# A change to a kernel

A Trainium2 kernel in Tile for eight cores. Each change is traced through the code before it is run; then its result is given, and at the end why.

## The reference

~~~python
import numpy as np
import jax
import jax.numpy as jnp
def _softmax(x, axis=-1):
    return jax.nn.softmax(x, axis=axis)
def _gelu(x):
    return jax.nn.gelu(x, approximate=True)
def _silu(x):
    return jax.nn.silu(x)
def _sigmoid(x):
    return jax.nn.sigmoid(x)
def _layernorm(x, axis=-1, eps=1e-05):
    m = jnp.mean(x, axis=axis, keepdims=True)
    v = jnp.var(x, axis=axis, keepdims=True)
    return (x - m) / jnp.sqrt(v + eps)
def _scatter_add(tgt, idx, src, axis=0):
    return tgt.at[idx].add(src)
def _segment_sum(src, seg, n):
    return jax.ops.segment_sum(src, seg, n)
kernel_name = 'mk_rec_standalone_d1_rec_r8_078547'
def setup_float32(seed: int=0):
    np.random.seed(seed)
    _w = jnp.asarray
    def _rec_inputs():
        import jax
        import jax.numpy as jnp
        _rk = jax.random.key(0)
        r_inputs = -4.11716e-05 + 1 * jax.random.normal(jax.random.fold_in(_rk, 1), (2048, 64, 256), jnp.float32)
        return r_inputs
    r_inputs = _rec_inputs()
    def _L0_rec_setup():
        import jax, jax.numpy as jnp
        import numpy as np
        B, N, D = (1024, 64, 256)
        key = jax.random.key(0)
        inputs = jax.random.normal(key, (B, N, D), dtype=jnp.float32)
        return {'inputs': inputs}
    _L0_rec_all = _L0_rec_setup()
    _L0_rec_in = {k: v for k, v in _L0_rec_all.items() if k in ()}
    del _L0_rec_all
    return {'r_inputs': r_inputs}
def reference_float32(r_inputs):
    import jax
    import jax.numpy as jnp
    def _L0_rec_ref(inputs):
        import jax, jax.numpy as jnp
        import numpy as np
        B, N, D = (1024, 64, 256)
        Z = jnp.einsum('bnd,bmd->bnm', inputs, inputs)
        n = inputs.shape[1]
        li, lj = jnp.tril_indices(n, k=-1)
        return Z[:, li, lj]
    y = _L0_rec_ref(r_inputs)
    return y
_drawn_inputs = setup_float32
def setup_float32(seed=0):
    import zlib
    import numpy as np
    out = dict(_drawn_inputs(seed))
    spreads = {}
    factors = {}
    for name, (base, spread) in spreads.items():
        noise = np.random.default_rng([zlib.crc32(name.encode()), seed]).standard_normal(out[name].shape)
        drawn = base * np.exp(spread * noise) if base else spread * noise
        out[name] = jnp.asarray(drawn.astype(out[name].dtype))
    for name, factor in factors.items():
        out[name] = (out[name] * factor).astype(out[name].dtype)
    return out
def setup_inputs():
    return {k: jnp.asarray(v).astype(jnp.bfloat16) for k, v in setup_float32(0).items()}
def reference(**inputs):
    out = reference_float32(**{k: v.astype(jnp.float32) for k, v in inputs.items()})
    return jax.tree.map(lambda v: v.astype(jnp.bfloat16), out)
~~~

## The kernel

This version passes the check below.

~~~python
import numpy as np
from concourse import mybir
import concourse.bass as bass
from concourse.ordered_engine_set import OrderedEngineSet
from concourse.libnrt import PhysicalAddress, get_dma_mask_from_physical, logical_to_physical_core_id
BF = mybir.dt.bfloat16
F32 = mybir.dt.float32
SP = mybir.EngineType.SP
PE = mybir.EngineType.PE
POOL = mybir.EngineType.Pool
NB = 9
NU = 2 * NB
LONE = NU - 1
OWN_U = 8
OWN_B = OWN_U // 2
OWN0 = 112 * LONE + 16
PARTS = [(2 * k, 2 * k + 2, 0, 112) for k in range(5)] + [(10, 11, 0, 112), (11, 12, 0, 112)]
PARTS += [(12, 14, 64, 112), (12, 14, 0, 64), (14, 16, 64, 112), (14, 15, 0, 64), (15, 16, 0, 64)]
PARTS += [(16, 17, 64, 112), (17, 18, 96, 112), (16, 17, 0, 64)]
RING = 6
FILL = 12
AHEAD = 4
EDGES = [0, 276, 861, 1431, 2016]
HSEG = 195
HORD = [2, 0, 1]
CW = 3 * HSEG
def input_shard_spec():
    return {}
def _segments():
    segs = [[] for _ in range(4)]
    for i in range(1, 64):
        o = i * (i - 1) // 2
        j = 0
        while j < i:
            cg = max(c for c in range(4) if EDGES[c] <= o + j)
            h, e0 = divmod(o + j - EDGES[cg], HSEG)
            e = min(i, EDGES[cg] + (h + 1) * HSEG - o, EDGES[cg + 1] - o)
            segs[cg].append((cg, h, e0, i, j, e))
            j = e
    for t in segs:
        t.sort(key=lambda v: HORD.index(v[1]))
    order, busy = [], [0.0] * 4
    while any(segs):
        cg = min((c for c in range(4) if segs[c]), key=lambda c: busy[c])
        v = segs[cg].pop(0)
        busy[cg] += max(25.0, 2 * (v[5] - v[4]) * 0.52)
        order.append(v)
    last = [max(n for n, v in enumerate(order) if v[1] == h) for h in range(3)]
    return order, last
def _part(u, rank):
    slot = 16 * (7 - rank)
    return next(i for i, (u0, u1, p0, p1) in enumerate(PARTS) if u0 <= u < u1 and p0 <= slot < p1)
def _row(u):
    return 112 * u - 96 * (u == LONE)
def _phys(arm, rank):
    return logical_to_physical_core_id(arm.logical - arm.logical % 8 + rank, arm.node_id_4, trn_type="TRN2")
def _split(mask, n):
    bits = [b for b in range(16) if mask >> b & 1]
    per = len(bits) // n
    return [sum(1 << b for b in bits[i * per : (i + 1) * per]) for i in range(n)]
def kernel(tc, ins, outs):
    nc = tc.nc
    x, out = ins["r_inputs"], outs[0]
    order, last_of = _segments()
    perm = [(n % 2) * 32 + n // 2 for n in range(64)]
    sel_np = np.zeros((128, 2, 64), np.float32)
    for c in range(2):
        for j in range(64):
            sel_np[c * 64 + perm[j], c, j] = 1.0
    sel_dram = nc.inline_tensor(sel_np.reshape(128, 128).astype(mybir.dt.np(BF)))
    pid = nc.sync.partition_id()
    others = pid != 0
    is0 = pid == 0
    is1 = pid == 1
    one = nc.tensor.partition_id() == 1
    blocks, zlast = one + NB, one + (NB + 1)
    aone = nc.scalar.partition_id() == 1
    with (
        tc.sbuf_pool(name="sb", bufs=1) as sb,
        tc.psum_pool(name="ps", bufs=1) as ps,
    ):
        sel = sb.tile([128, 2, 64], BF, name="sel")
        X = [sb.tile([128, 4, 512], BF, name=f"X{k}") for k in range(RING)]
        XT = [sb.tile([128, 4, 4, 2, 32, 2], BF, name=f"XT{k}") for k in range(2)]
        zs = sb.tile([128, 64, 2, 2, 4], BF, name="zs")
        ot = [sb.tile([128, 2, CW], BF, name=f"ot{k}") for k in range(NB)]
        land = [sb.tile([112, 2, 2016], BF, name=f"land{k}") for k in range(NB)]
        junk = sb.tile([128, 4], BF, name="junk")
        warm = sb.tile([128, 512], BF, name="warm")
        pg = [ps.tile([128, 4, 8, 64], F32, name=f"pg{k}") for k in range(2)]
        po = pg[1][:, 0:3].rearrange("p h (c e) m -> p h c (e m)", c=2)
        xl = [tc.alloc_semaphore(f"xl{j}") for j in range(2 * NU)]
        gsem, psem, osem = (tc.alloc_semaphore(n) for n in ("gsem", "psem", "osem"))
        tready = [[tc.alloc_semaphore(f"tready{h}{s}") for s in range(2)] for h in range(2)]
        zready = [tc.alloc_semaphore(f"zready{h}") for h in range(2)]
        vsem = tc.alloc_semaphore("vsem")
        asem = tc.alloc_semaphore("asem")
        wsem = tc.alloc_semaphore("wsem")
        ssem = tc.alloc_semaphore("ssem")
        done = {(osem, k + 2): [ot[k]] for k in range(NB - 1)}
        done[(osem, NB + 2)] = [ot[NB - 1], sel, zs, warm, junk] + pg + X + XT
        with tc.tile_critical(done=done):
            nc.scalar.dma_start(out=sel[:].rearrange("p c j -> p (c j)"), in_=sel_dram[:]).then_inc(ssem, 16)
            nc.vector.memset(warm[:], 1.0).then_inc(wsem, 1)
            nc.vector.memset(pg[1][:, 0:3], 0.0).then_inc(vsem, NB)
            nc.vector.memset(junk[:, 0:1], 0.0).then_inc(zready[1], 1)
            nc.vector.memset(junk[:, 1:2], 0.0).then_inc(osem, 1)
            vpid = nc.vector.partition_id()
            full, vone = (vpid != 0) * 16, vpid == 1
            def transpose(u, count):
                for s2 in range(2):
                    nc.vector.wait_ge(xl[2 * u + s2], count)
                    if u >= 2:
                        nc.vector.wait_ge(gsem, 2 * (u - 2) + s2 + 1)
                    tin = X[u % RING][:].rearrange("p (c s) (h b e) -> p s c h b e", s=2, h=2, b=4)
                    tout = XT[u % 2][:].rearrange("p b (c s) h r e -> p s c h b (r e)", s=2)
                    nc.vector.transpose(tout[:, s2].bitcast(F32), tin[:, s2].bitcast(F32)).then_inc(tready[u % 2][s2], 1)
            def evacuate(copy, h, g0, g1):
                return copy(zs[:, :, h, :, g0:g1].rearrange("p m s g -> p g s m"), pg[h][:, g0:g1, 0:2, :])
            for u in range(LONE):
                transpose(u, 16 if u < OWN_U else full)
            for k in (NB - 2, NB - 1):
                if k == NB - 1:
                    nc.vector.wait_ge(gsem, 4 * NB - 2)
                    evacuate(nc.vector.tensor_copy, 0, 2, 4).then_inc(vsem, 1)
                    with nc.vector.If(vone):
                        transpose(LONE, 16)
                        nc.vector.wait_ge(gsem, 4 * NB)
                        evacuate(nc.vector.tensor_copy, 1, 2, 4).then_inc(vsem, 1)
                nc.vector.wait_ge(psem, 3 * k + 2)
                cp = nc.vector.tensor_copy(
                    ot[k][:, :, HSEG * HORD[1] : HSEG * HORD[1] + HSEG], po[:, HORD[1], :, 0:HSEG]
                )
                if k == NB - 2:
                    nc.vector.wait_ge(asem, 1)
                    cp = nc.vector.memset(junk[:, 3:4], 0.0)
                cp.then_inc(osem, 1)
            def gram(half, s2):
                t = XT[half]
                for st in range(8):
                    cb, par = divmod(st, 2)
                    for c in range(2):
                        for g in range(4):
                            a = t[32 * g : 32 * g + 32, cb, 2 * c + s2, :, :, par].rearrange("p h r -> p (h r)")
                            mm = nc.tensor.matmul(
                                pg[half][64 * c : 64 * c + 64, g, s2, :], a, a,
                                start=(st == 0), stop=(st == 7),
                            )
                mm.then_inc(gsem, 1)
            def rows():
                for n, (cg, h, o, a, j0, j1) in enumerate(order):
                    mm = nc.tensor.matmul(
                        po[32 * cg : 32 * cg + 16, h, :, o : o + j1 - j0],
                        zs[:, perm[a]].rearrange("p a b c -> p (a b c)"),
                        sel[:, :, j0:j1],
                        start=True, stop=True,
                    )
                    if n in last_of:
                        mm.then_inc(psem, 1)
            nc.tensor.wait_ge(wsem, 1)
            for _ in range(FILL):
                nc.tensor.matmul(pg[0][:, 0], warm[:, 0:128], warm[:], start=True, stop=True)
            with nc.Fori(0, 2, engines=OrderedEngineSet([PE]), head_slot={PE: 0}) as turn, nc.tensor.If(turn > 0):
                nc.tensor.wait_ge(ssem, 16)
                with nc.tensor.Fori(1, NB + 1) as j:
                    nc.tensor.wait_ge(zready[0], j)
                    nc.tensor.wait_ge(tready[0][0], j)
                    gram(0, 0)
                    with nc.tensor.If(j > 1):
                        nc.tensor.wait_ge(zready[1], j)
                        nc.tensor.wait_ge(vsem, j)
                        rows()
                    nc.tensor.wait_ge(tready[0][1], j)
                    gram(0, 1)
                    with nc.tensor.If(j < blocks):
                        nc.tensor.matmul(pg[1][:, 3], warm[:, 0:128], warm[:], start=True, stop=True)
                        nc.tensor.wait_ge(osem, j)
                        for s2 in range(2):
                            nc.tensor.wait_ge(tready[1][s2], j)
                            gram(1, s2)
            nc.tensor.wait_ge(zready[1], zlast)
            nc.tensor.wait_ge(vsem, zlast)
            rows()
            nc.scalar.wait_ge(wsem, 1)
            nc.scalar.copy(junk[:, 2:3], warm[:, 0:1]).then_inc(zready[0], 1)
            for k in range(NB):
                if k < NB - 1:
                    for h in range(2):
                        nc.scalar.wait_ge(gsem, 4 * k + 2 * h + 2)
                        evacuate(nc.scalar.copy, h, 0, 4).then_inc(zready[h], 1)
                else:
                    nc.scalar.wait_ge(gsem, 4 * NB - 2)
                    evacuate(nc.scalar.copy, 0, 0, 2).then_inc(zready[1], 1)
                    with nc.scalar.If(aone):
                        nc.scalar.wait_ge(gsem, 4 * NB)
                        evacuate(nc.scalar.copy, 1, 0, 2).then_inc(zready[1], 1)
                for n, h in enumerate(HORD):
                    if k >= NB - 2 and n == 1:
                        continue
                    nc.scalar.wait_ge(psem, 3 * k + n + 1)
                    cp = nc.scalar.copy(ot[k][:, :, HSEG * h : HSEG * h + HSEG], po[:, h, :, 0:HSEG])
                cp.then_inc(asem if k == NB - 2 else osem, 1)
            def load(u, rows, flag):
                for s2 in range(2):
                    n = 2 * u + s2
                    if u >= RING:
                        nc.sync.wait_ge(tready[u % 2][s2], ((u - RING) // 2 + 1) * flag)
                    if n >= AHEAD:
                        nc.sync.wait_ge(xl[n - AHEAD], 16 * flag)
                    half = rows[:, 4 * s2 : 4 * s2 + 4].rearrange("c g (r h) d -> (g r) c (h d)", h=2)
                    dst = X[u % RING][:].rearrange("p (c s) f -> s p c f", s=2)
                    nc.sync.dma_start(out=dst[s2], in_=half).then_inc(xl[n], 16)
            with nc.sync.If(others):
                for u in range(LONE):
                    load(u, x[bass.ds((7 - pid) * 16 + _row(u), 16)].rearrange("(c b) a d -> c b a d", b=8), others)
                with nc.sync.If(is1):
                    r = _row(LONE) + 96
                    load(LONE, x[r : r + 16].rearrange("(c b) a d -> c b a d", b=8), is1)
            with nc.sync.If(is0):
                for u in range(OWN_U):
                    k, h = divmod(u, 2)
                    rows = x[OWN0 + 32 * k : OWN0 + 32 * k + 32].rearrange("(c b) a d -> c b a d", b=16)
                    load(u, rows[:, 8 * h : 8 * h + 8], is0)
        with tc.collective(
            replica_groups=[list(range(8))], sems=len(PARTS), shared_outs=[l[:] for l in land]
        ) as cc:
            for arm in tc.SwitchCoreId([POOL]):
                rank = arm.logical % 8
                to = _phys(arm, 0)
                pa = PhysicalAddress.from_phys(to)
                if rank == 0:
                    cc.wait_entry_barrier(synchronizes=[])
                    bits = [get_dma_mask_from_physical(_phys(arm, r), to).bit_count() for r in range(8)]
                    for sem, (u0, u1, p0, p1) in zip(cc.sems, PARTS):
                        n = (u1 - u0) * sum(bits[r] for r in range(1, 8) if p0 <= 16 * (7 - r) < p1)
                        cc.wait_inc(sem, n, acquire=[land[u0 // 2][p0:p1, u0 % 2 : u0 % 2 + u1 - u0]])
                    continue
                masks = _split(get_dma_mask_from_physical(_phys(arm, rank), to), 8)
                for u in range(NU if rank == 1 else LONE):
                    k, h = divmod(u, 2)
                    tr = []
                    for t, m in enumerate(masks):
                        c, p = divmod(2 * t, 8)
                        d = 16 * (7 - rank) + 8 * c + p
                        dst = land[k][d : d + 2, h]
                        sem = cc.sems[_part(u, rank)].sem
                        pieces = []
                        for cg in range(4):
                            e0, e1 = EDGES[cg : cg + 2]
                            q = 32 * cg + 8 * h + p
                            to_row = bass.Dst(dst[:, e0:e1], rid=pa.rid, pnc=pa.pnc, write_sem=sem)
                            pieces.append(([ot[k][q : q + 2, c, 0 : e1 - e0]], [to_row]))
                        tr.append(bass.RemoteDMATransfer(dma_engine_mask=m, pieces=pieces))
                    cc.remote_dma_fused(tr)
        with tc.manual_schedule(engines={SP}), tc.If(is0):
            for k, (u0, u1, p0, p1) in enumerate(PARTS):
                cuts = [(u0, u1, p0, p1)]
                if k == len(PARTS) - 1:
                    cuts = [(u0, u1, p0, 48), (u0, u1, 48, p1)]
                elif u1 - u0 == 2 and p0 == 0:
                    cuts = [(u0, u0 + 1, p0, p1), (u0 + 1, u1, p0, p1)]
                for a, b, p0, p1 in cuts:
                    rows = out[_row(a) : _row(a) + 112 * (b - a), :].rearrange("(h p) e -> p h e", p=112)
                    nc.sync.dma_start(out=rows[p0:p1], in_=land[a // 2][p0:p1, a % 2 : a % 2 + b - a])
                if k < OWN_B:
                    r = OWN0 + 32 * k
                    for cg in range(4):
                        e0, e1 = EDGES[cg : cg + 2]
                        nc.sync.dma_start(
                            out=out[r : r + 32, e0:e1].rearrange("(c q) e -> q c e", c=2),
                            in_=ot[k][32 * cg : 32 * cg + 16, :, 0 : e1 - e0],
                        )
~~~

## The check

Each version is built for the chip and then run in the instruction-level simulator with its race detector on. The run must end, and the outputs must be finite and agree with the reference within bounds. A version can fail by a data race, a semaphore race, a deadlock, NaN or inf, wrong values, a read of memory that it has not written, or a refusal by the build. The simulator fills memory that was never written with NaN and refuses most reads of bytes that still belong to an earlier tile. Tile gives a tile its slot at its first write; tiles of one tag take their slots in the order in which the code first writes them, while other ready work may be reordered; a deadlock over slots is found when the kernel is built.

## Change 1, to the kernel above

~~~diff
--- before.py
+++ after.py
@@ -14,9 +14,10 @@
 OWN_U = 8
 OWN_B = OWN_U // 2
 OWN0 = 112 * LONE + 16
-PARTS = [(2 * k, 2 * k + 2, 0, 112) for k in range(5)] + [(10, 11, 0, 112), (11, 12, 0, 112)]
-PARTS += [(12, 14, 64, 112), (12, 14, 0, 64), (14, 16, 64, 112), (14, 15, 0, 64), (15, 16, 0, 64)]
-PARTS += [(16, 17, 64, 112), (17, 18, 96, 112), (16, 17, 0, 64)]
+PARTS = [(0, 2, 0, 112), (2, 4, 0, 112)]
+PARTS += [v for u in (4, 6, 8, 10) for v in ((u, u + 2, 64, 112), (u, u + 2, 0, 64))]
+PARTS += [v for u in (12, 14) for v in ((u, u + 2, 64, 112), (u, u + 1, 0, 64), (u + 1, u + 2, 0, 64))]
+PARTS += [(16, 17, 64, 96), (16, 18, 96, 112), (16, 17, 0, 64)]
 RING = 6
 FILL = 12
 AHEAD = 4
@@ -50,8 +51,6 @@
 def _part(u, rank):
     slot = 16 * (7 - rank)
     return next(i for i, (u0, u1, p0, p1) in enumerate(PARTS) if u0 <= u < u1 and p0 <= slot < p1)
-def _row(u):
-    return 112 * u - 96 * (u == LONE)
 def _phys(arm, rank):
     return logical_to_physical_core_id(arm.logical - arm.logical % 8 + rank, arm.node_id_4, trn_type="TRN2")
 def _split(mask, n):
@@ -73,8 +72,8 @@
     is0 = pid == 0
     is1 = pid == 1
     one = nc.tensor.partition_id() == 1
-    blocks, zlast = one + NB, one + (NB + 1)
-    aone = nc.scalar.partition_id() == 1
+    blocks, zlast = nc.tensor.snap(one + NB), nc.tensor.snap(one + (NB + 1))
+    aone = nc.scalar.snap(nc.scalar.partition_id() == 1)
     with (
         tc.sbuf_pool(name="sb", bufs=1) as sb,
         tc.psum_pool(name="ps", bufs=1) as ps,
@@ -94,10 +93,11 @@
         tready = [[tc.alloc_semaphore(f"tready{h}{s}") for s in range(2)] for h in range(2)]
         zready = [tc.alloc_semaphore(f"zready{h}") for h in range(2)]
         vsem = tc.alloc_semaphore("vsem")
-        asem = tc.alloc_semaphore("asem")
+        dsem = tc.alloc_semaphore("dsem")
         wsem = tc.alloc_semaphore("wsem")
         ssem = tc.alloc_semaphore("ssem")
         done = {(osem, k + 2): [ot[k]] for k in range(NB - 1)}
+        done[(dsem, 1)] = [ot[NB - 2]]
         done[(osem, NB + 2)] = [ot[NB - 1], sel, zs, warm, junk] + pg + X + XT
         with tc.tile_critical(done=done):
             nc.scalar.dma_start(out=sel[:].rearrange("p c j -> p (c j)"), in_=sel_dram[:]).then_inc(ssem, 16)
@@ -106,9 +106,9 @@
             nc.vector.memset(junk[:, 0:1], 0.0).then_inc(zready[1], 1)
             nc.vector.memset(junk[:, 1:2], 0.0).then_inc(osem, 1)
             vpid = nc.vector.partition_id()
-            full, vone = (vpid != 0) * 16, vpid == 1
-            def transpose(u, count):
-                for s2 in range(2):
+            full, vone = nc.vector.snap((vpid != 0) * 16), nc.vector.snap(vpid == 1)
+            def transpose(u, count, halves=(0, 1)):
+                for s2 in halves:
                     nc.vector.wait_ge(xl[2 * u + s2], count)
                     if u >= 2:
                         nc.vector.wait_ge(gsem, 2 * (u - 2) + s2 + 1)
@@ -119,22 +119,21 @@
                 return copy(zs[:, :, h, :, g0:g1].rearrange("p m s g -> p g s m"), pg[h][:, g0:g1, 0:2, :])
             for u in range(LONE):
                 transpose(u, 16 if u < OWN_U else full)
-            for k in (NB - 2, NB - 1):
-                if k == NB - 1:
-                    nc.vector.wait_ge(gsem, 4 * NB - 2)
-                    evacuate(nc.vector.tensor_copy, 0, 2, 4).then_inc(vsem, 1)
-                    with nc.vector.If(vone):
-                        transpose(LONE, 16)
-                        nc.vector.wait_ge(gsem, 4 * NB)
-                        evacuate(nc.vector.tensor_copy, 1, 2, 4).then_inc(vsem, 1)
+            def copy_rows(k):
                 nc.vector.wait_ge(psem, 3 * k + 2)
-                cp = nc.vector.tensor_copy(
+                return nc.vector.tensor_copy(
                     ot[k][:, :, HSEG * HORD[1] : HSEG * HORD[1] + HSEG], po[:, HORD[1], :, 0:HSEG]
                 )
-                if k == NB - 2:
-                    nc.vector.wait_ge(asem, 1)
-                    cp = nc.vector.memset(junk[:, 3:4], 0.0)
-                cp.then_inc(osem, 1)
+            with nc.vector.If(vone):
+                transpose(LONE, 16, (0,))
+            copy_rows(NB - 2).then_inc(dsem, 1)
+            nc.vector.wait_ge(gsem, 4 * NB - 2)
+            evacuate(nc.vector.tensor_copy, 0, 2, 4).then_inc(vsem, 1)
+            with nc.vector.If(vone):
+                transpose(LONE, 16, (1,))
+                nc.vector.wait_ge(gsem, 4 * NB)
+                evacuate(nc.vector.tensor_copy, 1, 2, 4).then_inc(vsem, 1)
+            copy_rows(NB - 1).then_inc(osem, 1)
             def gram(half, s2):
                 t = XT[half]
                 for st in range(8):
@@ -175,6 +174,7 @@
                     with nc.tensor.If(j < blocks):
                         nc.tensor.matmul(pg[1][:, 3], warm[:, 0:128], warm[:], start=True, stop=True)
                         nc.tensor.wait_ge(osem, j)
+                        nc.tensor.wait_ge(vsem, j + 1)
                         for s2 in range(2):
                             nc.tensor.wait_ge(tready[1][s2], j)
                             gram(1, s2)
@@ -199,7 +199,7 @@
                         continue
                     nc.scalar.wait_ge(psem, 3 * k + n + 1)
                     cp = nc.scalar.copy(ot[k][:, :, HSEG * h : HSEG * h + HSEG], po[:, h, :, 0:HSEG])
-                cp.then_inc(asem if k == NB - 2 else osem, 1)
+                cp.then_inc(osem, 1)
             def load(u, rows, flag):
                 for s2 in range(2):
                     n = 2 * u + s2
@@ -212,9 +212,9 @@
                     nc.sync.dma_start(out=dst[s2], in_=half).then_inc(xl[n], 16)
             with nc.sync.If(others):
                 for u in range(LONE):
-                    load(u, x[bass.ds((7 - pid) * 16 + _row(u), 16)].rearrange("(c b) a d -> c b a d", b=8), others)
+                    load(u, x[bass.ds((7 - pid) * 16 + 112 * u, 16)].rearrange("(c b) a d -> c b a d", b=8), others)
                 with nc.sync.If(is1):
-                    r = _row(LONE) + 96
+                    r = 112 * LONE
                     load(LONE, x[r : r + 16].rearrange("(c b) a d -> c b a d", b=8), is1)
             with nc.sync.If(is0):
                 for u in range(OWN_U):
@@ -253,16 +253,9 @@
                         tr.append(bass.RemoteDMATransfer(dma_engine_mask=m, pieces=pieces))
                     cc.remote_dma_fused(tr)
         with tc.manual_schedule(engines={SP}), tc.If(is0):
-            for k, (u0, u1, p0, p1) in enumerate(PARTS):
-                cuts = [(u0, u1, p0, p1)]
-                if k == len(PARTS) - 1:
-                    cuts = [(u0, u1, p0, 48), (u0, u1, 48, p1)]
-                elif u1 - u0 == 2 and p0 == 0:
-                    cuts = [(u0, u0 + 1, p0, p1), (u0 + 1, u1, p0, p1)]
-                for a, b, p0, p1 in cuts:
-                    rows = out[_row(a) : _row(a) + 112 * (b - a), :].rearrange("(h p) e -> p h e", p=112)
-                    nc.sync.dma_start(out=rows[p0:p1], in_=land[a // 2][p0:p1, a % 2 : a % 2 + b - a])
-                if k < OWN_B:
+            for u0, u1, p0, p1 in PARTS:
+                k = u0 // 2
+                if k < OWN_B and p1 == 112:
                     r = OWN0 + 32 * k
                     for cg in range(4):
                         e0, e1 = EDGES[cg : cg + 2]
@@ -270,3 +263,14 @@
                             out=out[r : r + 32, e0:e1].rearrange("(c q) e -> q c e", c=2),
                             in_=ot[k][32 * cg : 32 * cg + 16, :, 0 : e1 - e0],
                         )
+                cuts = [(u0, u1, p0, p1)]
+                if u0 == NU - 2 and p0 == 0:
+                    cuts = [(u0, u1, p0, 48), (u0, u1, 48, p1)]
+                elif u1 - u0 == 2 and p0 == 0 and u0 != 4:
+                    cuts = [(u0, u0 + 1, p0, p1), (u0 + 1, u1, p0, p1)]
+                for a, b, p0, p1 in cuts:
+                    if b == NU:
+                        rows = out[112 * a + p0 : 112 * LONE + 16, :].rearrange("(h p) e -> p h e", h=2)
+                    else:
+                        rows = out[112 * a : 112 * b, :].rearrange("(h p) e -> p h e", p=112)[p0:p1]
+                    nc.sync.dma_start(out=rows, in_=land[a // 2][p0:p1, a % 2 : a % 2 + b - a])
~~~

### Trace

1. Hunks in order.
 - `PARTS` is recut from 15 to 19 entries, which touches `cc.sems`, the `land` slices and the out stores.
 - `_row` is removed.
 - `blocks`, `zlast`, `aone`, `full` and `vone` are snapped.
 - `asem` becomes `dsem`, and `done` gains `(dsem, 1): [ot[7]]`.
 - `transpose` takes `halves`.
 - VectorE's tail is reordered: half of unit 17 is transposed early, `copy_rows(7)` increments `dsem`, `copy_rows(8)` increments `osem`.
 - TensorE gains `wait_ge(vsem, j + 1)`.
 - ScalarE always increments `osem`.
 - Load addresses drop `_row`.
 - The store loop on SP is rewritten, with rank 0's own rows first.

2. Coverage of `PARTS`. The count is 2 + 8 + 6 + 3 = 19. Units 0 to 3 have slots 0:112. Units 4 to 11 have 64:112 and 0:64 per pair. Units 12 to 15 have 64:112 per pair and 0:64 singly. Unit 16 has 64:96, 96:112 (with unit 17) and 0:64. Rank r has slot `16 * (7 - rank)`: rank 1 is 96, rank 2 is 80, rank 3 is 64, rank 7 is 0. `_part(16, 1)`: (16,17,64,96) fails `slot < p1`, and (16,18,96,112) takes it. `_part(17, 1)` takes the same entry. `_part(13, 5)`, slot 32, takes (13,14,0,64). Every sender finds an entry.

3. Receive counts. For (16,18,96,112), `n = 2 * bits[1]`, and rank 1 sends both units over all its mask bits on that semaphore. For (16,17,64,96) only ranks 2 and 3 match, once each. (12,13,0,64) counts ranks 4 to 7 once. Each expected sum equals what is sent, so no wait is short or early.

4. Semaphore space: 36 `xl`, 3, 4, 2 and 4 others give 49 as before, and the collective takes 19 instead of 15. The Trainium skill gives 256 per core; four more is a small growth. Any separate cap on `sems=` is not printed.

5. Addresses. Old `r = 112*17 - 96 + 96 = 1904`; new `r = 112 * LONE = 1904`. For u < 17 `_row(u)` was `112 * u`. The loads are identical.

6. Stores. For (16,18,96,112), `b == NU`, so the rows are `out[1792 + 96 : 1904 + 16]` = 1888:1920, 32 rows viewed as h=2, p=16. h=0 gives 1888 to 1903, which is unit 16 slots 96:112; h=1 gives 1904 to 1919, unit 17. The source `land[8][96:112, 0:2]` has 16 partitions and 2 halves: shapes agree. (16,17,0,64) is cut at 48 with b = 17 and takes the ordinary branch. (4,6,0,64) stays whole: `out[448:672]` as p h e, sliced 0:64, against `land[2][0:64, 0:2]`. (13,14,0,64) reads `land[6][0:64, 1:2]`. Rows 0 to 1919 are each written once.

7. Own rows. `k < OWN_B and p1 == 112` holds for (0,2), (2,4), (4,6,64,112), (6,8,64,112), so k = 0, 1, 2, 3 once each. `k` and `p1` are tested before the inner loop rebinds `p0, p1`. Rows 1920 to 2047 are complete. SP meets them in order after its loads, and `ot[k]` at `osem` 2 to 5 needs nothing from those stores; no cycle appears.

8. `osem` values. VectorE's memset gives 1; ScalarE k=0..7 gives 2..9; k=8 gives one more from ScalarE and one from VectorE, total 11. Could VectorE's last increment arrive before ScalarE's k=7 one and fake the 9? `copy_rows(8)` waits `psem` 26, from the final `rows()`, which waits `zready[1] >= zlast`, at least 10. The tenth is ScalarE's k=8 evacuation, behind its k=7 copy on a strict FIFO queue. Order holds. Value 10 can come from either engine, but only 11 is waited for beyond 9.

9. Does `osem >= 9` still free po for TensorE at j=9 on rank 1? It now covers only ScalarE's banks 2 and 1 (`HORD` = 2, 0, 1). VectorE's copy of bank 0 is not in it. The added `nc.tensor.wait_ge(vsem, j + 1)` asks for 10: memset gave `NB` = 9, and the tenth is the VectorE evacuation issued after `copy_rows(7)`. VectorE is strict FIFO, and the evacuation's completion follows the copy, so `gram(1, s2)` into pg[1] bank 0 is behind the read. For j=1 the wait is 2, for j=8 it is 9, both met by the memset.

10. Does that wait close a cycle? By j=8 `gsem` is 32; at j=9 gram(0,0) and gram(0,1) make 34 before the wait. The evacuation needs `4*9 - 2 = 34`. In front of it VectorE has half 0 of unit 17, needing `gsem` 31 and `xl[34]`, and `copy_rows(7)`, needing `psem` 23 from `rows()` at j=9, which precedes gram(0,1). `xl[34]` waits on `tready[1][0] >= 6` (unit 11) and `xl[30]`, both earlier. No cycle.

11. Early half of unit 17: it writes `XT[1]`, s2=0, last read by gram(1,0) at j=8, whose increment is 31; the wait is `2*15 + 0 + 1 = 31`. `tready[1][0]` becomes 9. Half 1 waits 32 and sets `tready[1][1]` to 9. TensorE at j=9 waits 9 on both, then `gsem` reaches 36 for `wait_ge(gsem, 4 * NB)`.

12. Final rows on the other cores: `zlast` is 10. `vsem` 10 lies behind `copy_rows(7)`, `zready[1]` 10 behind ScalarE's k=7 copies. Bank reuse of po is ordered. zs is overwritten only after `gsem` 34, behind rows for k=7 on TensorE, whose matmuls complete in program order.

13. Release of `ot[7]`. It now stands under both `(osem, 9)` and `(dsem, 1)`, one per writer. If both apply, the remote send follows both copies. How `done` combines a tile listed twice is not printed; if one key replaced the other, a send could race a copy. The lines state both conditions, so this remains a residual doubt.

14. Snapped values are used in `If` and waits. The earlier code used comparison results as numbers (`16 * flag`) and in `If` alike, and each value is snapped on the engine that uses it. `junk[:, 3:4]` loses its only writer and has no reader; `asem` has no remaining user.

15. Weighing: no certain fault was found. The riskiest access is rank 1's gram(1) into pg[1] bank 0 at j=9, closed by `nc.tensor.wait_ge(vsem, j + 1)`; next is `ot[7]` with its two release conditions. The forecast is that the version passes, with a data race on `ot[7]` the main alternative.

Verdict before the run: it passes the check (chance of passing: 80 in 100).

### Result

The version passed the check.

## Why change 1 passed

A near version gave wrong values:

~~~text
AssertionError: relative error 1.538417e-01 > 2e-2
assert 0.1538416739504054 < 0.02
~~~

From that version to this one (the hunks that bear on the fault; 7 others are left out):

~~~diff
--- before.py
+++ after.py
@@ -52,6 +52,4 @@
     slot = 16 * (7 - rank)
     return next(i for i, (u0, u1, p0, p1) in enumerate(PARTS) if u0 <= u < u1 and p0 <= slot < p1)
-def _row(u):
-    return 112 * u - 96 * (u == LONE)
 def _phys(arm, rank):
     return logical_to_physical_core_id(arm.logical - arm.logical % 8 + rank, arm.node_id_4, trn_type="TRN2")
@@ -256,14 +255,6 @@
         with tc.manual_schedule(engines={SP}), tc.If(is0):
             for u0, u1, p0, p1 in PARTS:
-                cuts = [(u0, u1, p0, p1)]
-                if u0 == NU - 2 and p0 == 0:
-                    cuts = [(u0, u1, p0, 48), (u0, u1, 48, p1)]
-                elif u1 - u0 == 2 and p0 == 0 and u0 != 4:
-                    cuts = [(u0, u0 + 1, p0, p1), (u0 + 1, u1, p0, p1)]
-                for a, b, p0, p1 in cuts:
-                    rows = out[_row(a) : _row(a) + 112 * (b - a), :].rearrange("(h p) e -> p h e", p=112)
-                    nc.sync.dma_start(out=rows[p0:p1], in_=land[a // 2][p0:p1, a % 2 : a % 2 + b - a])
                 k = u0 // 2
-                if k < OWN_B and p0 == 0:
+                if k < OWN_B and p1 == 112:
                     r = OWN0 + 32 * k
                     for cg in range(4):
@@ -273,2 +264,13 @@
                             in_=ot[k][32 * cg : 32 * cg + 16, :, 0 : e1 - e0],
                         )
+                cuts = [(u0, u1, p0, p1)]
+                if u0 == NU - 2 and p0 == 0:
+                    cuts = [(u0, u1, p0, 48), (u0, u1, 48, p1)]
+                elif u1 - u0 == 2 and p0 == 0 and u0 != 4:
+                    cuts = [(u0, u0 + 1, p0, p1), (u0 + 1, u1, p0, p1)]
+                for a, b, p0, p1 in cuts:
+                    if b == NU:
+                        rows = out[112 * a + p0 : 112 * LONE + 16, :].rearrange("(h p) e -> p h e", h=2)
+                    else:
+                        rows = out[112 * a : 112 * b, :].rearrange("(h p) e -> p h e", p=112)[p0:p1]
+                    nc.sync.dma_start(out=rows, in_=land[a // 2][p0:p1, a % 2 : a % 2 + b - a])
~~~

The easiest place to break is the address of unit 17's 16 rows. `PARTS` now joins units 16 and 17 in `(16, 18, 96, 112)`, but unit 17's rows begin at 1904, only 16 rows after that entry's unit 16 rows (1888), not 112.

This version handles it with `if b == NU:` and `out[112 * a + p0 : 112 * LONE + 16, :]`, split with `h=2`. That is rows 1888 to 1919: `h` = 0 gives 1888 to 1903, and `h` = 1 gives 1904 to 1919, the rows loaded from `r = 112 * LONE`.

The near version used `out[_row(a) : _row(a) + 112 * (b - a), :]` with `p=112`. With `a` = 16, that takes rows 1792 to 2015, so partitions 96 to 111 of `h` = 1 land at rows 2000 to 2015. Those are rank 0's own rows (block k = 2 covers 1984 to 2015), and rows 1904 to 1919 get no store.

The message fits, by arithmetic on the code: 16 rows left zero and 16 holding unrelated values of equal size give about sqrt((16 + 32) / 2048) = 0.153, against the printed 0.1538. That the unwritten rows read as zero is likely; the message names no rows.

The first kernel kept unit 17 in its own entry, `(17, 18, 96, 112)`, where `_row(17)` = 1808 put partition 96 at row 1904.

On a chip. No chip run of this version is shown, and a pass in the simulator leaves that open.

The trace in hindsight. The forecast was right. Step 6 decided it: it worked out rows 1888 to 1919 for the joined entry and matched both halves to units 16 and 17. Step 15 ranks the Gram write and `ot[7]` as riskier, though the near run broke on the store address.



Step 13 rested on builder behaviour that is not printed, how `done` combines `ot[7]` under two keys; the pass shows that the detector reported no race there. Step 4 left open a cap on `sems=`; the build accepted 19.

To carry over. When transfer entries are merged so that one store covers a full block and a short one, compute the destination row of each half's first and last partition, since a uniform stride of 112 does not hold for the short block.
